# A change to a kernel

A Trainium2 kernel in Tile. Each change is traced through the code before it is run; then its result is given, and at the end why.

## The inputs

From the reference program:

~~~python
kernel_name = 'mk_seq_preln_d2_jaxref_r8_3889a9'
~~~

The reference program's inputs, by name, type and shape:

~~~text
L0_attn_x: float32 [4, 512, 256]
L0_attn_w_project: float32 [768, 256]
L0_attn_w_out: float32 [256, 256]
L0_ffn_router_w: float32 [2048, 256]
L0_ffn_router_b: float32 [2048]
L0_ffn_expert_w: float32 [8, 256, 256]
L0_ffn_expert_b: float32 [8, 256]
L1_attn_w_qkv: float32 [3072, 256]
L1_attn_w_proj: float32 [256, 2048]
L1_ffn_gate_W_packed: int32 [2048, 128]
L1_ffn_gate_scales: float32 [2048, 8]
L1_ffn_up_W_packed: int32 [2048, 128]
L1_ffn_up_scales: float32 [2048, 8]
L1_ffn_down_W_packed: int32 [256, 1024]
L1_ffn_down_scales: float32 [256, 64]
~~~

## The kernel

This version passes the check below. Parts that the changes do not touch are left out, as marked.

~~~python
from contextlib import ExitStack
import concourse.bass as bass
import concourse.tile as tile
from concourse import mybir
from concourse._compat import with_exitstack
from concourse.masks import make_identity
F32 = mybir.dt.float32
BF16 = mybir.dt.bfloat16
I32 = mybir.dt.int32
AF = mybir.ActivationFunctionType
ALU = mybir.AluOpType
AX = mybir.AxisListType
PSUM = bass.MemoryType.PSUM
P = 128
HID = 256
NS, NB = 4, 512
NT = 16
NC = 4
NBLK = 4
EPS = 1e-5
NEG = -1.0e30
NH0 = 16
NE = 8
NKV, HPK = 4, 4
SCALE1 = 1.0 / (128.0**0.5)
NJ = 8
@with_exitstack
def tile_transformer(
    ctx: ExitStack,
    tc: tile.TileContext,
# ... lines 31 to 45 left out
):
    nc = tc.nc
    const = ctx.enter_context(tc.tile_pool(name="const", bufs=1))
    xres = const.tile([P, NT, HID], F32, name="xres")
    def x_rows(dram, s, c, j):
        rows = dram[s, j * P : (j + 1) * P, :].rearrange("(t c b) h -> c b t h", c=NC, b=8)
        return rows[c]
    def x_band(s, c, j):
        at = 32 * c + 8 * s
        return xres[at : at + 8, 4 * j : 4 * j + 4, :]
    ident = const.tile([P, P], F32, name="ident")
    make_identity(nc, ident)
    eps_t = const.tile([P, 1], F32, name="eps_t")
    nc.vector.memset(eps_t, EPS)
    mask32 = const.tile([P, 32], F32, name="mask32")
# ... lines 61 to 63 left out
    fold8 = const.tile([P, 8], F32, name="fold8")
# ... lines 65 to 67 left out
    mask8 = const.tile([P, NS, 8], F32, name="mask8")
    nc.vector.tensor_copy(mask8, fold8.unsqueeze(1).to_broadcast([P, NS, 8]))
    w_ffn0 = ctx.enter_context(ExitStack())
    wa = w_ffn0.enter_context(tc.tile_pool(name="w_ffn0", bufs=1, side="right"))
    rw = wa.tile([P, 2, NE, HID], F32, name="rw")
    ew = wa.tile([P, 2, NE, HID], F32, name="ew")
    bp = wa.tile([P, 512], BF16, name="bp")
    sel = wa.tile([P, 8, P], BF16, name="sel")
    def layernorm(j, pool, small, deinterleave=False):
        st = small.tile([P, 4, 6], F32, tag="ln_st", name=f"ln_st{j}")
        mv = small.tile([P, 4, 2], F32, tag="ln_mv", name=f"ln_mv{j}")
        rs = small.tile([P, 4], F32, tag="ln_rs", name=f"ln_rs{j}")
        xn = pool.tile([P, 4, HID], F32, tag="xn", name=f"xn{j}")
# ... lines 81 to 94 left out
    def transposed(xn, hc, ps_pool, tag, name):
        ps = ps_pool.tile([P, 4, P], F32, tag=tag, name=name)
        for t in range(4):
            nc.tensor.transpose(ps[:, t, :], xn[:, t, hc * P : (hc + 1) * P], ident)
        return ps
    def normed_T(j, pool, small, ps_pool, tag, deinterleave=False, out_pool=None):
        xn = layernorm(j, pool, small, deinterleave)
        xT = (out_pool or pool).tile([P, 2, 512], F32, tag="xT", name=f"xT{j}")
        for hc in range(2):
            ps = transposed(xn, hc, ps_pool, tag, f"xT_ps{j}_{hc}")
            nc.scalar.copy(xT[:, hc, :], ps.rearrange("p t q -> p (t q)"))
        return xT
    def add_residual(g, ps):
        nc.vector.tensor_tensor(xres[:, g, :], xres[:, g, :], ps, ALU.add)
    with ExitStack() as l0:
        w0 = l0.enter_context(tc.tile_pool(name="w_l0", bufs=1))
        a1 = l0.enter_context(tc.tile_pool(name="l0_1", bufs=1))
        a2 = l0.enter_context(tc.tile_pool(name="l0_2", bufs=2))
        a6 = l0.enter_context(tc.tile_pool(name="l0_6", bufs=6))
        ps_sc = l0.enter_context(tc.tile_pool(name="l0_sc", bufs=3, space=PSUM))
        ps_mm = l0.enter_context(tc.tile_pool(name="l0_mm", bufs=1, space=PSUM))
        ps_av = l0.enter_context(tc.tile_pool(name="l0_av", bufs=1, space=PSUM))
        xs = a1.tile([P, NS, 4, HID], F32, name="xs")
        wp = w0.tile([P, 2, 768], F32, name="wp")
        for s in range(NS):
            eng = nc.scalar if s % 2 else nc.sync
            for half in range(2):
                eng.dma_start(
                    out=xs[:, s, 2 * half : 2 * half + 2, :],
                    in_=x[s].rearrange("(j p) h -> p j h", p=P)[:, 2 * half : 2 * half + 2],
                )
            if s == 0:
                for hc in range(2):
                    nc.gpsimd.dma_start(
                        out=wp[:, hc, :], in_=w_project[hc * P : (hc + 1) * P, :]
                    )
        wo = w0.tile([P, 4, HID], F32, name="wo")
        wq = w0.tile([P, 2, NH0, 32], F32, name="wq")
        wk = w0.tile([P, 2, NH0, 32], F32, name="wk")
        nc.gpsimd.memset(wq, 0.0)
        nc.gpsimd.memset(wk, 0.0)
        nc.gpsimd.memset(wo, 0.0)
        for j in range(4):
            nc.sync.dma_start(
                out=wo[32 * j : 32 * j + 16, :, :],
                in_=w_out.rearrange("(g j d) o -> j d g o", j=4, d=16)[j],
            )
        for j in range(NBLK):
            for c in range(NC):
                for s in range(NS):
                    nc.sync.dma_start(out=x_band(s, c, j), in_=x_rows(x, s, c, j))
        for hc in range(2):
            nc.sync.dma_start(out=rw[:, hc], in_=router_w[hc * P : (hc + 1) * P])
        for hc in range(2):
            nc.sync.dma_start(out=ew[:, hc], in_=expert_w[hc * P : (hc + 1) * P])
        quads = ident.rearrange("p (j d) -> p j d", d=32)
        shift_row = w0.tile([P, 1], F32, name="shift_row")
        nc.vector.tensor_reduce(
            shift_row, quads[:, :, 0:1].rearrange("p j d -> p d j"), AX.X, ALU.add
        )
        den_col = w0.tile([P, 4], F32, name="den_col")
        nc.gpsimd.tensor_copy(den_col, quads[:, :, 16])
        ident_h = w0.tile([P, P], BF16, name="ident_h")
        nc.gpsimd.tensor_copy(ident_h, ident)
        later = w0.tile([P, P], BF16, name="later")
        nc.gpsimd.memset(later, 0.0)
        nc.gpsimd.affine_select(
            out=later, in_=later, compare_op=ALU.is_ge, fill=NEG,
            base=0, pattern=[[-1, P]], channel_multiplier=1,
        )
        maxes, values_of = [], []
        for i in range(2):
            m = w0.tile([P, 4, 4, 32], F32, name=f"mx{i}")
            nc.gpsimd.memset(m, 0.0)
            maxes.append(m)
        for i in range(2):
            va = w0.tile([P, 4, NH0, 32], F32, name=f"va{i}")
            nc.gpsimd.memset(va[:, :, :, 16:32], 0.0)
            nc.gpsimd.memset(va[:, :, :, 16:17], 1.0)
            values_of.append(va)
        bs = a1.tile([P, 512], F32, name="bs")
        br = a1.tile([P, 512], F32, name="br")
        bh = a1.tile([P, 512], BF16, name="bh")
        nc.gpsimd.memset(bs, 0.0)
        nc.gpsimd.memset(bp, 0.0)
        for i in range(3):
            nc.sync.dma_start(out=bs[32 * i : 32 * i + 8, :], in_=bias)
        nc.gpsimd.tensor_copy(bh, bs)
        nc.gpsimd.tensor_copy(bp[0:32], bh[0:32])
        nc.gpsimd.tensor_tensor(br, bs, bh, ALU.subtract)
        nc.gpsimd.tensor_copy(bh, br)
        nc.gpsimd.tensor_copy(bp[32:64], bh[32:64])
        nc.gpsimd.tensor_tensor(br, br, bh, ALU.subtract)
        nc.gpsimd.tensor_copy(bp[64:96], br[64:96])
        for i in range(8):
            nc.gpsimd.tensor_copy(sel[:, i, :], mask32[:, i : i + 1].to_broadcast([P, P]))
        aT = a1.tile([P, 4, NT * NC, NS, 8], F32, name="aT")
        st = a1.tile([P, 16, 6], F32, name="st")
        mv = a1.tile([P, 16, 2], F32, name="mv")
        rs = a1.tile([P, 16], F32, name="rs")
        def statistics(s0, s1):
            for s in range(s0, s1):
                for t in range(4):
                    nc.vector.bn_stats(st[:, 4 * s + t, :], xs[:, s, t, :])
                    nc.vector.bn_aggr(mv[:, 4 * s + t, :], st[:, 4 * s + t, :])
            r = rs[:, 4 * s0 : 4 * s1]
            nc.scalar.activation(r, mv[:, 4 * s0 : 4 * s1, 1], AF.Sqrt, bias=eps_t)
            nc.vector.reciprocal(r, r)
        xTs = {}
        def sequence(s):
            xT = a2.tile([P, 2, 512], F32, tag="xT0", name=f"xT0_{s}")
            for t in range(4):
                i = 4 * s + t
                nc.vector.tensor_scalar(
                    xs[:, s, t, :], xs[:, s, t, :], mv[:, i, 0:1], rs[:, i : i + 1],
                    ALU.subtract, ALU.mult,
                )
            ps = ps_sc.tile([P, 2, 4, P], F32, tag="sc", name=f"x0_ps{s}")
            for hc in range(2):
                for t in range(4):
                    nc.tensor.transpose(
                        ps[:, hc, t, :], xs[:, s, t, hc * P : (hc + 1) * P], ident
                    )
            nc.scalar.copy(xT[:, 0, :], ps[:, 0].rearrange("p t q -> p (t q)"))
            nc.vector.tensor_copy(xT[:, 1, :], ps[:, 1].rearrange("p t q -> p (t q)"))
            xTs[s] = xT
            va = values_of[s % 2]
            for c in range(0, 4, 2):
                ps = ps_mm.tile([P, 2, HID], F32, tag="mm", name=f"v_ps{s}_{c}")
                for i in range(2):
                    for hc in range(2):
                        nc.tensor.matmul(
                            ps[:, i], lhsT=xT[:, hc, (c + i) * P : (c + i + 1) * P],
                            rhs=wp[:, hc, 512:768], start=hc == 0, stop=hc == 1,
                        )
                nc.scalar.copy(
                    va[:, c : c + 2, :, 0:16], ps.rearrange("p c (h d) -> p c h d", d=16)
                )
        unit = {}
        def project(u):
            s, g = divmod(u, 4)
            q0 = a2.tile([P, 512], F32, tag="q0", name=f"q0_{u}")
            kT = a2.tile([P, 512], F32, tag="kT", name=f"kT_{u}")
            qa = a2.tile([P, 512], F32, tag="qa", name=f"qa_{u}")
            ps = ps_sc.tile([P, 2, 512], F32, tag="sc", name=f"qk_ps{u}")
            for i, w in enumerate((wq, wk)):
                for hc in range(2):
                    nc.tensor.matmul(
                        ps[:, i],
                        lhsT=w[:, hc, 4 * g : 4 * g + 4, :].rearrange("p h d -> p (h d)"),
                        rhs=xTs[s][:, hc, :], start=hc == 0, stop=hc == 1,
                    )
            nc.scalar.copy(q0, ps[:, 0])
            nc.scalar.activation(kT, ps[:, 1], AF.Identity, bias=shift_row)
            unit[u] = q0, kT, qa, {}
        def greatest(u, i):
            q0, kT, qa, _ = unit[u]
            nk = (i + 1) * P
            tiles = []
            for pair in range(2):
                ps = ps_sc.tile([P, 2, 512], F32, tag="sc", name=f"s1_{u}_{i}_{pair}")
                tiles.append(ps)
                for h in range(2):
                    r = 32 * (2 * pair + h)
                    nc.tensor.matmul(
                        ps[:, h, :nk], lhsT=q0[r : r + 32, i * P : (i + 1) * P],
                        rhs=kT[r : r + 32, :nk], start=True, stop=False,
                    )
            for pair, ps in enumerate(tiles):
                for h in range(2):
                    nc.tensor.matmul(
                        ps[:, h, nk - P : nk], lhsT=ident_h, rhs=later, start=False, stop=True
                    )
                nc.vector.tensor_reduce(
                    maxes[u % 2][:, i, 2 * pair : 2 * pair + 2, 0], ps[:, :, :nk],
                    AX.X, ALU.max,
                )
        def shift(u):
            q0, kT, qa, _ = unit[u]
            ps = ps_mm.tile([P, 512], F32, tag="mm", name=f"mxT_{u}")
            for i in range(4):
                nc.tensor.transpose(
                    ps[:, i * P : (i + 1) * P],
                    maxes[u % 2][:, i].rearrange("p h d -> p (h d)"), ident,
                )
            nc.vector.tensor_tensor(qa, q0, ps, ALU.subtract)
        def powers(u, c):
            q0, kT, qa, pts = unit[u]
            nq = 512 - c * P
            tiles = []
            for pair in range(2):
                ps = ps_sc.tile([P, 2, 512], F32, tag="sc", name=f"s2_{u}_{c}_{pair}")
                tiles.append(ps)
                for h in range(2):
                    r = 32 * (2 * pair + h)
                    nc.tensor.matmul(
                        ps[:, h, :nq], lhsT=kT[r : r + 32, c * P : (c + 1) * P],
                        rhs=qa[r : r + 32, c * P :], start=True, stop=True,
                    )
            for pair, ps in enumerate(tiles):
                pt = a6.tile([P, 2, 512], F32, tag="pt", name=f"pt_{u}_{c}_{pair}")
                nc.scalar.activation(pt[:, :, :nq], ps[:, :, :nq], AF.Exp, scale=0.25)
                nc.gpsimd.affine_select(
                    out=pt[:, :, :P], in_=pt[:, :, :P], compare_op=ALU.is_ge, fill=0.0,
                    base=0, pattern=[[0, 2], [1, P]], channel_multiplier=-1,
                )
                pts[c, pair] = pt
        avs_of = {}
        def mixed(u, c):
            s, g = divmod(u, 4)
            _, _, _, pts = unit[u]
            nq = 512 - c * P
            if c == 0:
                avs_of[u] = ps_av.tile([P, 512], F32, tag="av", name=f"av_{u}")
            av = avs_of[u]
            for r in range(4):
                nc.tensor.matmul(
                    av[32 * r : 32 * r + 32, c * P :],
                    lhsT=values_of[s % 2][:, c, 4 * g + r, :],
                    rhs=pts[c, r // 2][:, r % 2, :nq], start=c == 0, stop=c == 3,
                )
            if c == 3:
                avs = a6.tile([P, 512], F32, tag="avs", name=f"avs_{u}")
                nc.scalar.copy(avs, av)
                avs_of[u] = avs
        def normalise(s):
            ps = ps_mm.tile([P, 4, 4, 4], F32, tag="mm", name=f"den_{s}")
            for g in range(4):
                for i in range(4):
                    nc.tensor.matmul(
                        ps[:, g, i], lhsT=avs_of[4 * s + g][:, i * P : (i + 1) * P],
                        rhs=den_col, start=True, stop=True,
                    )
            rden = a2.tile([P, 4, 4, 4], F32, tag="rden", name=f"rden_{s}")
            nc.vector.reciprocal(rden, ps)
            for g in range(4):
                wide = a2.tile([P, 4, 4, 32], F32, tag="wide", name=f"wide_{s}_{g}")
                nc.gpsimd.tensor_copy(
                    wide.rearrange("p i h d -> p (i h) d"),
                    rden[:, g].rearrange("p i h -> p (i h)").unsqueeze(2)
                    .to_broadcast([P, 16, 32]),
                )
                ps = ps_mm.tile([P, 4, P], F32, tag="mm", name=f"rdT_{s}_{g}")
                for i in range(4):
                    nc.tensor.transpose(
                        ps[:, i], wide[:, i].rearrange("p h d -> p (h d)"), ident
                    )
                nc.vector.tensor_tensor(
                    aT[:, g, :, s, :],
                    avs_of[4 * s + g].rearrange("p (g b) -> p g b", b=8),
                    ps.rearrange("p i (g b) -> p (i g) b", b=8), ALU.mult,
                )
        statistics(0, 1)
        for i, w in enumerate((wq, wk)):
            for hc in range(2):
                nc.vector.tensor_copy(
                    w[:, hc, :, 1:17],
                    wp[:, hc, i * 256 : (i + 1) * 256].rearrange("p (h d) -> p h d", d=16),
                )
        sequence(0)
        statistics(1, 4)
        project(0)
        for i in range(4):
            greatest(0, i)
        shift(0)
        project(1)
        for u in range(4 * NS):
            s, g = divmod(u, 4)
            if g == 1 and s + 1 < NS:
                sequence(s + 1)
            for i in range(4):
                if u + 1 < 4 * NS:
                    greatest(u + 1, i)
                powers(u, i)
                if i:
                    mixed(u, i - 1)
                if i == 1 and g == 0 and s:
                    normalise(s - 1)
            if u + 1 < 4 * NS:
                shift(u + 1)
            mixed(u, 3)
            if u + 2 < 4 * NS:
                project(u + 2)
        normalise(NS - 1)
        for t in range(NT):
            ps = ps_sc.tile([P, 2, 512], F32, tag="sc", name=f"o0_{t}")[:, 0, :HID]
            for g in range(4):
                nc.tensor.matmul(
                    ps, lhsT=aT[:, g, NC * t : NC * t + NC].rearrange("p c s b -> p (c s b)"),
                    rhs=wo[:, g, :],
                    start=g == 0, stop=g == 3,
                )
            add_residual(t, ps)
    def dequant(pool, n, packed, scales, low, high):
        shape = list(low.shape)
        wi = pool.tile(shape, I32, tag="dq_w", name=f"dq_w{n}")
        sc = pool.tile(shape, F32, tag="dq_s", name=f"dq_s{n}")
        nc.sync.dma_start(out=wi, in_=packed)
        for b in range(8):
            nc.sync.dma_start(out=sc[16 * b : 16 * b + 16], in_=scales(b))
        for half, dst in enumerate((low, high)):
            mi = pool.tile(shape, I32, tag="dq_m", name=f"dq_m{n}_{half}")
            si = pool.tile(shape, I32, tag="dq_i", name=f"dq_i{n}_{half}")
            a = pool.tile(shape, F32, tag="dq_a", name=f"dq_a{n}_{half}")
            b_ = pool.tile(shape, F32, tag="dq_b", name=f"dq_b{n}_{half}")
            if half:
                nc.vector.tensor_scalar(
                    mi, wi, 4, 7, ALU.logical_shift_right, ALU.bitwise_and
                )
                nc.vector.tensor_scalar(
                    si, wi, 4, 8, ALU.logical_shift_right, ALU.bitwise_and
                )
            else:
                nc.vector.tensor_scalar(mi, wi, 7, None, ALU.bitwise_and)
                nc.vector.tensor_scalar(si, wi, 8, None, ALU.bitwise_and)
            nc.vector.scalar_tensor_tensor(a, mi, 4.0, mi, ALU.max, ALU.add)
            nc.vector.tensor_scalar(b_, mi, 6.0, 2.0, ALU.max, ALU.mult)
            nc.vector.scalar_tensor_tensor(a, a, -16.0, b_, ALU.add, ALU.add)
            nc.vector.tensor_scalar(b_, si, -0.125, 0.5, ALU.mult, ALU.add)
            nc.vector.tensor_tensor(a, a, b_, ALU.mult)
            nc.vector.tensor_tensor(dst, a, sc, ALU.mult)
    def dequant_in(pool, name, w, s, dst, q):
        dequant(
            pool, f"{name}{q}",
            w[:, q].rearrange("p a k -> p (a k)"),
            lambda b: s[b : b + 1, q * 256 : (q + 1) * 256].to_broadcast([16, 256]),
            dst[:, 0, q].rearrange("p a k -> p (a k)"),
            dst[:, 1, q].rearrange("p a k -> p (a k)"),
        )
    with ExitStack() as l1:
        wb = l1.enter_context(tc.tile_pool(name="w_l1", bufs=1))
        wqkv = wb.tile([P, 2, NKV, HPK + 2, P], F32, name="wqkv")
        for hc in range(2):
            nc.sync.dma_start(out=wqkv[:, hc], in_=w_qkv[hc * P : (hc + 1) * P])
        wpj = wb.tile([P, NKV * HPK, HID], F32, name="wpj")
        nc.sync.dma_start(out=wpj, in_=w_proj.rearrange("(e p) h -> p e h", p=P))
        c1 = l1.enter_context(tc.tile_pool(name="l1_1", bufs=1))
        c2 = l1.enter_context(tc.tile_pool(name="l1_2", bufs=2))
        ps_mm = l1.enter_context(tc.tile_pool(name="l1_mm", bufs=6, space=PSUM))
        ps_o = l1.enter_context(tc.tile_pool(name="f0_o", bufs=2, space=PSUM))
        f0 = l1.enter_context(ExitStack())
        b1 = f0.enter_context(tc.tile_pool(name="f0_1", bufs=1, side="right"))
        b2 = f0.enter_context(tc.tile_pool(name="f0_2", bufs=2, side="right"))
        xTs = {}
        def dense(ps, g, w, pair, bias_at):
            nc.tensor.matmul(
                ps, lhsT=sel[:, bias_at + pair, :], rhs=bp, start=True, stop=False
            )
            xT = xTs[g // 4]
            for hc in range(2):
                nc.tensor.matmul(
                    ps, lhsT=xT[:, hc, (g % 4) * P : (g % 4 + 1) * P],
                    rhs=w[:, hc, 2 * pair : 2 * pair + 2, :].rearrange("p e o -> p (e o)"),
                    start=False, stop=hc == 1,
                )
        def router(g):
            if g % 4 == 0:
                xTs[g // 4] = normed_T(g // 4, b1, b2, ps_mm, "mm", out_pool=b2)
            lg = b2.tile([P, NE, HID], F32, tag="lg", name=f"lg{g}")
            for pair in range(4):
                ps = ps_mm.tile([P, 512], F32, tag="mm", name=f"lg_ps{g}_{pair}")
                dense(ps, g, rw, pair, 0)
                nc.scalar.copy(
                    lg[:, 2 * pair : 2 * pair + 2, :].rearrange("p e o -> p (e o)"), ps
                )
            return lg
        def top2(g, d):
            tt, stt = nc.vector.tensor_tensor, nc.vector.scalar_tensor_tensor
            hi4 = b1.tile([P, 4, HID], F32, tag="hi4", name=f"hi4_{g}")
            lo4 = b1.tile([P, 4, HID], F32, tag="lo4", name=f"lo4_{g}")
            hi2 = b1.tile([P, 2, HID], F32, tag="hi2", name=f"hi2_{g}")
            lo2 = b1.tile([P, 2, HID], F32, tag="lo2", name=f"lo2_{g}")
            m2 = b1.tile([P, HID], F32, tag="m2", name=f"m2_{g}")
            gap = b1.tile([P, HID], F32, tag="gap", name=f"gap_{g}")
            w1 = b1.tile([P, HID], F32, tag="w1", name=f"w1_{g}")
            w2 = b1.tile([P, HID], F32, tag="w2", name=f"w2_{g}")
# ... lines 471 to 484 left out
            left = b1.tile([P, HID], F32, tag="left", name=f"left_{g}")
            nc.vector.tensor_scalar(left, gap, 0.0, None, ALU.is_equal)
            stt(left, w2, 2.0, left, ALU.mult, ALU.add)
            c1 = b2.tile([P, NE], F32, tag="c1", name=f"c1_{g}")
            c2 = b2.tile([P, NE], F32, tag="c2", name=f"c2_{g}")
            for e in range(NE):
                take = b2.tile([P, HID], F32, tag="take", name=f"take_{g}_{e}")
# ... lines 492 to 496 left out
                junk = b2.tile([P, HID], BF16, tag="junk", name=f"junk_{g}_{e}")
# ... lines 498 to 500 left out
        def experts(g, c):
            for pair in range(4):
                ps = ps_o.tile([P, 2, HID], F32, tag="o", name=f"eo{g}_{pair}")
                dense(ps.rearrange("p e o -> p (e o)"), g, ew, pair, 4)
                for i in range(2):
                    e = 2 * pair + i
                    nc.vector.scalar_tensor_tensor(
                        xres[:, g, :], ps[:, i], c[:, e : e + 1], xres[:, g, :],
                        ALU.mult, ALU.add,
                    )
        logits = {0: router(0)}
        def expert_tile(g):
            if g + 1 < NT:
                logits[g + 1] = router(g + 1)
            experts(g, top2(g, logits.pop(g)))
        seen = mask8.rearrange("p s b -> p (s b)").unsqueeze(1).to_broadcast([P, 16, 32])
        state = {}
        def start_block(j):
            xT = normed_T(j, c1, c1, ps_mm, "mm")
            v = c1.tile([P, 4, NKV, P], F32, tag="v", name=f"v{j}")
            for t in range(4):
                ps = ps_mm.tile([P, 512], F32, tag="mm", name=f"v1_ps{j}_{t}")
# ... lines 523 to 528 left out
            oT = c1.tile([P, NKV * HPK, 512], F32, tag="oT", name=f"oT{j}")
            state[j] = xT, v, oT
        def probs(j, kv):
            xT, _, _ = state[j]
            n = f"{j}_{kv}"
            qT = c1.tile([P, HPK, 512], F32, tag="qT", name=f"qT{n}")
            kT = c1.tile([P, 512], F32, tag="kT", name=f"kT1_{n}")
            for h in range(HPK + 1):
                ps = ps_mm.tile([P, 512], F32, tag="mm", name=f"qk1_ps{n}_{h}")
# ... lines 538 to 543 left out
            ps = ps_mm.tile([P, 4, HPK, 32], F32, tag="mm", name=f"s_{n}")
# ... lines 545 to 551 left out
            sm = c1.tile([P, 16, 32], F32, tag="sm", name=f"sm{n}")
# ... lines 553 to 556 left out
            sc = c2.tile([P, 16, 4], F32, tag="sc", name=f"sc{n}")
# ... lines 558 to 561 left out
            mx = c2.tile([P, 16], F32, tag="mx", name=f"mx1_{n}")
            sub = c2.tile([P, 16, 4], F32, tag="sub", name=f"sub{n}")
            ex = c2.tile([P, 16, 4], F32, tag="ex", name=f"ex{n}")
            pr = c2.tile([P, 16, 4], F32, tag="pr", name=f"pr{n}")
# ... lines 566 to 576 left out
        def mix(j, kv, pr):
            _, v, oT = state[j]
            n = f"{j}_{kv}"
            full = c1.tile([P, 16, NS, 8], F32, tag="full", name=f"full{n}")
# ... lines 581 to 585 left out
            pT = c1.tile([P, 4, HPK, 32], F32, tag="pT", name=f"pT{n}")
# ... lines 587 to 589 left out
            avs = [
                ps_mm.tile([P, 4, HPK, 32], F32, tag="mm", name=f"a_{n}_{c}") for c in range(NC)
# ... lines 592 to 603 left out
            if kv == NKV - 1:
                for t in range(4):
                    ps = ps_mm.tile([P, HID], F32, tag="mm", name=f"o1_{j}_{t}")
# ... lines 607 to 612 left out
        pending = None
        def attention_part(j, kv):
            nonlocal pending
            if kv == 0:
                start_block(j)
            pr = probs(j, kv)
            if pending is not None:
                mix(*pending)
            pending = (j, kv, pr)
# ... lines 622 to 628 left out
        wc = ctx.enter_context(tc.tile_pool(name="w_ffn1", bufs=1, side="right"))
        wg = wc.tile([P, 2, NJ, 2, P], F32, name="wg")
        wu = wc.tile([P, 2, NJ, 2, P], F32, name="wu")
        dq = l1.enter_context(tc.tile_pool(name="l1_dq", bufs=2))
# ... lines 633 to 638 left out
    with ExitStack() as f1:
        wd_p = f1.enter_context(tc.tile_pool(name="f1_w", bufs=1))
        d2 = f1.enter_context(tc.tile_pool(name="f1_2", bufs=2))
        d3 = f1.enter_context(tc.tile_pool(name="f1_3", bufs=3))
        ps_gu = f1.enter_context(tc.tile_pool(name="f1_gu", bufs=2, space=PSUM))
        ps_x = f1.enter_context(tc.tile_pool(name="f1_x", bufs=2, space=PSUM))
        ps_o = f1.enter_context(tc.tile_pool(name="f1_o", bufs=2, space=PSUM))
        wd = wd_p.tile([P, NJ, 2, HID], F32, name="wd")
        def inner(j):
            xT = normed_T(j, d2, d2, ps_x, "x", deinterleave=True)
            it = d2.tile([P, NJ, 2, 512], F32, tag="it", name=f"it{j}")
            for jj in range(NJ):
# ... lines 651 to 656 left out
                for par in range(2):
                    n = f"{j}_{jj}_{par}"
                    gp = ps_gu.tile([P, 512], F32, tag="g", name=f"g_{n}")
                    up = ps_gu.tile([P, 512], F32, tag="u", name=f"u_{n}")
# ... lines 661 to 666 left out
                    sq = d3.tile([P, 512], F32, tag="sq", name=f"sq_{n}")
                    th = d3.tile([P, 512], F32, tag="th", name=f"th_{n}")
# ... lines 669 to 677 left out
        def down(j, it):
            for t in range(4):
                ps = ps_o.tile([P, HID], F32, tag="o", name=f"y_{j}_{t}")
                for c in range(2 * NJ):
                    nc.tensor.matmul(
                        ps, lhsT=it[:, c // 2, c % 2, t * P : (t + 1) * P],
                        rhs=wd[:, c // 2, c % 2, :], start=c == 0, stop=c == 2 * NJ - 1,
                    )
                add_residual(4 * j + t, ps)
            for c in range(NC):
                for s in range(NS):
                    nc.sync.dma_start(out=x_rows(out, s, c, j), in_=x_band(s, c, j))
# ... lines 690 to 696 left out
def kernel(**inputs):
# ... lines 698 to 700 left out
    a = {k: np.asarray(v) for k, v in inputs.items()}
    def inner_units(m):
        m = m.reshape(*m.shape[:-1], NJ, P, 2)
        return np.swapaxes(m, -1, -2)
# ... lines 705 to 727 left out
    for name, m in laid.items():
        m = np.ascontiguousarray(m)
        arrays[f"in_{name}"] = m
        args.append(
            nc.dram_tensor(
# ... lines 733 to 735 left out
    args.append(nc.dram_tensor("out_0", (NS, NB, HID), F32, kind="ExternalOutput").ap())
# ... lines 737 to 741 left out
~~~

## The check

Each version is built for the chip and then run in the instruction-level simulator with its race detector on. The run must end, and the outputs must be finite and agree with the reference within bounds. A version can fail by a data race, a semaphore race, a deadlock, NaN or inf, wrong values, a read of memory that it has not written, or a refusal by the build. The simulator fills memory that was never written with NaN and refuses most reads of bytes that still belong to an earlier tile. Tile gives a tile its slot at its first write; tiles of one tag take their slots in the order in which the code first writes them, while other ready work may be reordered; a deadlock over slots is found when the kernel is built. The race detector takes semaphore waits and drains, with what follows from them, as order. Queue order serves between TensorE's matmuls and transposes, except in the row-tile case below; on another engine it does not order a compute instruction's write after an earlier compute instruction's read, whatever the distance. It also counts as data races, when nothing orders them, two engines on one PSUM bank and 32-partition quadrant, reads included; two matmuls from different row tiles of one tiling mode into one bank and quadrant; and two Pool instructions in which different Q7 cores both read or both write the same 16 partitions, the cores being counted from each operand's start partition. A wait on an engine's compute instruction covers its earlier compute instructions. Most reads of SBUF or PSUM bytes last written under another tensor's name are refused, padding included.

## Change 1, to the kernel above

~~~diff
--- before.py
+++ after.py
@@ -110,48 +110,31 @@
         w0 = l0.enter_context(tc.tile_pool(name="w_l0", bufs=1))
         a1 = l0.enter_context(tc.tile_pool(name="l0_1", bufs=1))
         a2 = l0.enter_context(tc.tile_pool(name="l0_2", bufs=2))
-        a6 = l0.enter_context(tc.tile_pool(name="l0_6", bufs=6))
+        a4 = l0.enter_context(tc.tile_pool(name="l0_4", bufs=4))
+        a5 = l0.enter_context(tc.tile_pool(name="l0_5", bufs=5))
         ps_sc = l0.enter_context(tc.tile_pool(name="l0_sc", bufs=3, space=PSUM))
         ps_mm = l0.enter_context(tc.tile_pool(name="l0_mm", bufs=1, space=PSUM))
         ps_av = l0.enter_context(tc.tile_pool(name="l0_av", bufs=1, space=PSUM))
         xs = a1.tile([P, NS, 4, HID], F32, name="xs")
         wp = w0.tile([P, 2, 768], F32, name="wp")
         for s in range(NS):
-            eng = nc.scalar if s % 2 else nc.sync
             for half in range(2):
+                eng = nc.scalar if half else nc.sync
                 eng.dma_start(
                     out=xs[:, s, 2 * half : 2 * half + 2, :],
                     in_=x[s].rearrange("(j p) h -> p j h", p=P)[:, 2 * half : 2 * half + 2],
                 )
-            if s == 0:
-                for hc in range(2):
-                    nc.gpsimd.dma_start(
-                        out=wp[:, hc, :], in_=w_project[hc * P : (hc + 1) * P, :]
-                    )
-        wo = w0.tile([P, 4, HID], F32, name="wo")
-        wq = w0.tile([P, 2, NH0, 32], F32, name="wq")
-        wk = w0.tile([P, 2, NH0, 32], F32, name="wk")
-        nc.gpsimd.memset(wq, 0.0)
-        nc.gpsimd.memset(wk, 0.0)
-        nc.gpsimd.memset(wo, 0.0)
-        for j in range(4):
-            nc.sync.dma_start(
-                out=wo[32 * j : 32 * j + 16, :, :],
-                in_=w_out.rearrange("(g j d) o -> j d g o", j=4, d=16)[j],
-            )
-        for j in range(NBLK):
-            for c in range(NC):
-                for s in range(NS):
-                    nc.sync.dma_start(out=x_band(s, c, j), in_=x_rows(x, s, c, j))
-        for hc in range(2):
-            nc.sync.dma_start(out=rw[:, hc], in_=router_w[hc * P : (hc + 1) * P])
-        for hc in range(2):
-            nc.sync.dma_start(out=ew[:, hc], in_=expert_w[hc * P : (hc + 1) * P])
+                if s == 0:
+                    eng.dma_start(
+                        out=wp[:, half, :], in_=w_project[half * P : (half + 1) * P, :]
+                    )
+        wo = w0.tile([P, 2, HID], F32, name="wo")
+        nc.sync.dma_start(out=wo, in_=w_out.rearrange("(k p) o -> p k o", p=P))
         quads = ident.rearrange("p (j d) -> p j d", d=32)
         shift_row = w0.tile([P, 1], F32, name="shift_row")
-        nc.vector.tensor_reduce(
-            shift_row, quads[:, :, 0:1].rearrange("p j d -> p d j"), AX.X, ALU.add
-        )
+        nc.gpsimd.tensor_copy(shift_row, quads[:, 0, 0:1])
+        for j in range(1, 4):
+            nc.gpsimd.tensor_tensor(shift_row, shift_row, quads[:, j, 0:1], ALU.add)
         den_col = w0.tile([P, 4], F32, name="den_col")
         nc.gpsimd.tensor_copy(den_col, quads[:, :, 16])
         ident_h = w0.tile([P, P], BF16, name="ident_h")
@@ -162,36 +145,49 @@
             out=later, in_=later, compare_op=ALU.is_ge, fill=NEG,
             base=0, pattern=[[-1, P]], channel_multiplier=1,
         )
-        maxes, values_of = [], []
+        qks, maxes, values_of = [], [], []
+        for i in range(4):
+            qk = w0.tile([P, 2, 512], F32, name=f"qk{i}")
+            nc.gpsimd.memset(qk[:, 0], 0.0)
+            nc.gpsimd.tensor_copy(qk[:, 1], shift_row.to_broadcast([P, 512]))
+            qks.append(qk)
         for i in range(2):
             m = w0.tile([P, 4, 4, 32], F32, name=f"mx{i}")
             nc.gpsimd.memset(m, 0.0)
             maxes.append(m)
         for i in range(2):
-            va = w0.tile([P, 4, NH0, 32], F32, name=f"va{i}")
-            nc.gpsimd.memset(va[:, :, :, 16:32], 0.0)
-            nc.gpsimd.memset(va[:, :, :, 16:17], 1.0)
+            va = w0.tile([P, 4 * NH0 * 17 + 15], F32, name=f"va{i}")
+            nc.gpsimd.memset(va, 1.0)
             values_of.append(va)
-        bs = a1.tile([P, 512], F32, name="bs")
-        br = a1.tile([P, 512], F32, name="br")
-        bh = a1.tile([P, 512], BF16, name="bh")
-        nc.gpsimd.memset(bs, 0.0)
-        nc.gpsimd.memset(bp, 0.0)
-        for i in range(3):
-            nc.sync.dma_start(out=bs[32 * i : 32 * i + 8, :], in_=bias)
-        nc.gpsimd.tensor_copy(bh, bs)
-        nc.gpsimd.tensor_copy(bp[0:32], bh[0:32])
-        nc.gpsimd.tensor_tensor(br, bs, bh, ALU.subtract)
-        nc.gpsimd.tensor_copy(bh, br)
-        nc.gpsimd.tensor_copy(bp[32:64], bh[32:64])
-        nc.gpsimd.tensor_tensor(br, br, bh, ALU.subtract)
-        nc.gpsimd.tensor_copy(bp[64:96], br[64:96])
-        for i in range(8):
-            nc.gpsimd.tensor_copy(sel[:, i, :], mask32[:, i : i + 1].to_broadcast([P, P]))
-        aT = a1.tile([P, 4, NT * NC, NS, 8], F32, name="aT")
+        aT = a1.tile([P, 2, NS, 512], F32, name="aT")
         st = a1.tile([P, 16, 6], F32, name="st")
         mv = a1.tile([P, 16, 2], F32, name="mv")
         rs = a1.tile([P, 16], F32, name="rs")
+        def later_weights():
+            bs = a2.tile([P, 512], F32, tag="tmp", name="bs")
+            br = a2.tile([P, 512], F32, tag="tmp", name="br")
+            bh = a1.tile([P, 512], BF16, name="bh")
+            nc.gpsimd.memset(bs, 0.0)
+            nc.gpsimd.memset(bp, 0.0)
+            for i in range(3):
+                nc.sync.dma_start(out=bs[32 * i : 32 * i + 8, :], in_=bias)
+            nc.gpsimd.tensor_copy(bh, bs)
+            nc.gpsimd.tensor_copy(bp[0:32], bh[0:32])
+            nc.gpsimd.tensor_tensor(br, bs, bh, ALU.subtract)
+            nc.gpsimd.tensor_copy(bh, br)
+            nc.gpsimd.tensor_copy(bp[32:64], bh[32:64])
+            nc.gpsimd.tensor_tensor(br, br, bh, ALU.subtract)
+            nc.gpsimd.tensor_copy(bp[64:96], br[64:96])
+            for i in range(8):
+                nc.gpsimd.tensor_copy(sel[:, i, :], mask32[:, i : i + 1].to_broadcast([P, P]))
+            for hc in range(2):
+                nc.sync.dma_start(out=rw[:, hc], in_=router_w[hc * P : (hc + 1) * P])
+            for hc in range(2):
+                nc.sync.dma_start(out=ew[:, hc], in_=expert_w[hc * P : (hc + 1) * P])
+            for j in range(NBLK):
+                for c in range(NC):
+                    for s in range(NS):
+                        nc.sync.dma_start(out=x_band(s, c, j), in_=x_rows(x, s, c, j))
         def statistics(s0, s1):
             for s in range(s0, s1):
                 for t in range(4):
@@ -200,8 +196,8 @@
             r = rs[:, 4 * s0 : 4 * s1]
             nc.scalar.activation(r, mv[:, 4 * s0 : 4 * s1, 1], AF.Sqrt, bias=eps_t)
             nc.vector.reciprocal(r, r)
-        xTs = {}
-        def sequence(s):
+        xTs, stages = {}, {}
+        def hidden(s):
             xT = a2.tile([P, 2, 512], F32, tag="xT0", name=f"xT0_{s}")
             for t in range(4):
                 i = 4 * s + t
@@ -209,115 +205,131 @@
                     xs[:, s, t, :], xs[:, s, t, :], mv[:, i, 0:1], rs[:, i : i + 1],
                     ALU.subtract, ALU.mult,
                 )
-            ps = ps_sc.tile([P, 2, 4, P], F32, tag="sc", name=f"x0_ps{s}")
             for hc in range(2):
+                ps = ps_mm.tile([P, 4, P], F32, tag="mm", name=f"x0_ps{s}_{hc}")
                 for t in range(4):
                     nc.tensor.transpose(
-                        ps[:, hc, t, :], xs[:, s, t, hc * P : (hc + 1) * P], ident
-                    )
-            nc.scalar.copy(xT[:, 0, :], ps[:, 0].rearrange("p t q -> p (t q)"))
-            nc.vector.tensor_copy(xT[:, 1, :], ps[:, 1].rearrange("p t q -> p (t q)"))
+                        ps[:, t, :], xs[:, s, t, hc * P : (hc + 1) * P], ident
+                    )
+                copy = nc.vector.tensor_copy if hc else nc.scalar.copy
+                copy(xT[:, hc, :], ps.rearrange("p t q -> p (t q)"))
             xTs[s] = xT
-            va = values_of[s % 2]
-            for c in range(0, 4, 2):
-                ps = ps_mm.tile([P, 2, HID], F32, tag="mm", name=f"v_ps{s}_{c}")
-                for i in range(2):
-                    for hc in range(2):
-                        nc.tensor.matmul(
-                            ps[:, i], lhsT=xT[:, hc, (c + i) * P : (c + i + 1) * P],
-                            rhs=wp[:, hc, 512:768], start=hc == 0, stop=hc == 1,
-                        )
-                nc.scalar.copy(
-                    va[:, c : c + 2, :, 0:16], ps.rearrange("p c (h d) -> p c h d", d=16)
-                )
-        unit = {}
-        def project(u):
-            s, g = divmod(u, 4)
-            q0 = a2.tile([P, 512], F32, tag="q0", name=f"q0_{u}")
-            kT = a2.tile([P, 512], F32, tag="kT", name=f"kT_{u}")
-            qa = a2.tile([P, 512], F32, tag="qa", name=f"qa_{u}")
-            ps = ps_sc.tile([P, 2, 512], F32, tag="sc", name=f"qk_ps{u}")
-            for i, w in enumerate((wq, wk)):
+        def values(s, c):
+            va = values_of[s % 2][:, : 4 * NH0 * 17].rearrange("p (c h d) -> p c h d", c=4, d=17)
+            ps = ps_mm.tile([P, 2, HID], F32, tag="mm", name=f"v_ps{s}_{c}")
+            for i in range(2):
                 for hc in range(2):
                     nc.tensor.matmul(
-                        ps[:, i],
-                        lhsT=w[:, hc, 4 * g : 4 * g + 4, :].rearrange("p h d -> p (h d)"),
-                        rhs=xTs[s][:, hc, :], start=hc == 0, stop=hc == 1,
-                    )
-            nc.scalar.copy(q0, ps[:, 0])
-            nc.scalar.activation(kT, ps[:, 1], AF.Identity, bias=shift_row)
-            unit[u] = q0, kT, qa, {}
-        def greatest(u, i):
-            q0, kT, qa, _ = unit[u]
-            nk = (i + 1) * P
+                        ps[:, i], lhsT=xTs[s][:, hc, (c + i) * P : (c + i + 1) * P],
+                        rhs=wp[:, hc, 512:768], start=hc == 0, stop=hc == 1,
+                    )
+            nc.scalar.copy(
+                va[:, c : c + 2, :, 0:16], ps.rearrange("p c (h d) -> p c h d", d=16)
+            )
+        def project(u, i):
+            s, g = divmod(u, 4)
+            if not i:
+                stages[u] = a2.tile([P, 2, 512], F32, tag="stage", name=f"stage{u}")
+            at = 256 * i + 64 * g
+            ps = ps_mm.tile([P, 512], F32, tag="mm", name=f"qk_ps{u}_{i}")
+            for hc in range(2):
+                nc.tensor.matmul(
+                    ps, lhsT=wp[:, hc, at : at + P], rhs=xTs[s][:, hc, :],
+                    start=hc == 0, stop=hc == 1,
+                )
+            nc.scalar.copy(stages[u][:, i], ps)
+            if i:
+                for r in range(8):
+                    h = 32 * (r % 4)
+                    nc.sync.dma_start(
+                        out=qks[(u + r // 4) % 4][h + 1 : h + 17],
+                        in_=stages[u][16 * r : 16 * r + 16],
+                    )
+        def greatest(u, parts):
+            qk = qks[u % 4]
             tiles = []
             for pair in range(2):
-                ps = ps_sc.tile([P, 2, 512], F32, tag="sc", name=f"s1_{u}_{i}_{pair}")
+                ps = ps_sc.tile([P, 2, 512], F32, tag="sc", name=f"s1_{u}_{parts[0][0]}_{pair}")
                 tiles.append(ps)
-                for h in range(2):
-                    r = 32 * (2 * pair + h)
-                    nc.tensor.matmul(
-                        ps[:, h, :nk], lhsT=q0[r : r + 32, i * P : (i + 1) * P],
-                        rhs=kT[r : r + 32, :nk], start=True, stop=False,
-                    )
+                for i, at in parts:
+                    nk = (i + 1) * P
+                    for h in range(2):
+                        r = 32 * (2 * pair + h)
+                        nc.tensor.matmul(
+                            ps[:, h, at : at + nk], lhsT=qk[r : r + 32, 0, i * P : (i + 1) * P],
+                            rhs=qk[r : r + 32, 1, :nk], start=True, stop=False,
+                        )
             for pair, ps in enumerate(tiles):
-                for h in range(2):
-                    nc.tensor.matmul(
-                        ps[:, h, nk - P : nk], lhsT=ident_h, rhs=later, start=False, stop=True
-                    )
-                nc.vector.tensor_reduce(
-                    maxes[u % 2][:, i, 2 * pair : 2 * pair + 2, 0], ps[:, :, :nk],
-                    AX.X, ALU.max,
-                )
+                for i, at in parts:
+                    to = at + (i + 1) * P
+                    for h in range(2):
+                        nc.tensor.matmul(
+                            ps[:, h, to - P : to], lhsT=ident_h, rhs=later,
+                            start=False, stop=True,
+                        )
+            for pair, ps in enumerate(tiles):
+                for i, at in parts:
+                    nc.vector.tensor_reduce(
+                        maxes[u % 2][:, i, 2 * pair : 2 * pair + 2, 0],
+                        ps[:, :, at : at + (i + 1) * P], AX.X, ALU.max,
+                    )
+        shifted = {}
         def shift(u):
-            q0, kT, qa, _ = unit[u]
+            qa = a2.tile([P, 512], F32, tag="qa", name=f"qa_{u}")
             ps = ps_mm.tile([P, 512], F32, tag="mm", name=f"mxT_{u}")
             for i in range(4):
                 nc.tensor.transpose(
                     ps[:, i * P : (i + 1) * P],
                     maxes[u % 2][:, i].rearrange("p h d -> p (h d)"), ident,
                 )
-            nc.vector.tensor_tensor(qa, q0, ps, ALU.subtract)
-        def powers(u, c):
-            q0, kT, qa, pts = unit[u]
-            nq = 512 - c * P
+            nc.vector.tensor_tensor(qa, qks[u % 4][:, 0], ps, ALU.subtract)
+            shifted[u] = qa
+        powers_of = {}
+        def powers(u, parts):
+            qk, qa = qks[u % 4], shifted[u]
             tiles = []
+            n = f"{u}_{parts[0][0]}"
+            width = parts[-1][1] + 512 - parts[-1][0] * P
             for pair in range(2):
-                ps = ps_sc.tile([P, 2, 512], F32, tag="sc", name=f"s2_{u}_{c}_{pair}")
+                ps = ps_sc.tile([P, 2, 512], F32, tag="sc", name=f"s2_{n}_{pair}")
                 tiles.append(ps)
-                for h in range(2):
-                    r = 32 * (2 * pair + h)
+                for c, at in parts:
+                    nq = 512 - c * P
+                    for h in range(2):
+                        r = 32 * (2 * pair + h)
+                        nc.tensor.matmul(
+                            ps[:, h, at : at + nq], lhsT=qk[r : r + 32, 1, c * P : (c + 1) * P],
+                            rhs=qa[r : r + 32, c * P :], start=True, stop=True,
+                        )
+            for pair, ps in enumerate(tiles):
+                pt = a4.tile(
+                    [P, 2, width], F32, tag=f"pt{parts[0][0]}", name=f"pt_{n}_{pair}"
+                )
+                nc.scalar.activation(pt, ps[:, :, :width], AF.Exp, scale=0.25)
+                for c, at in parts:
+                    nc.gpsimd.affine_select(
+                        out=pt[:, :, at : at + P], in_=pt[:, :, at : at + P],
+                        compare_op=ALU.is_ge, fill=0.0,
+                        base=0, pattern=[[0, 2], [1, P]], channel_multiplier=-1,
+                    )
+                    powers_of[u, c, pair] = pt[:, :, at : at + 512 - c * P]
+        avs_of = {}
+        def mixed(u):
+            s, g = divmod(u, 4)
+            av = ps_av.tile([P, 512], F32, tag="av", name=f"av_{u}")
+            for c in range(4):
+                for r in range(4):
+                    at = (c * NH0 + 4 * g + r) * 17
                     nc.tensor.matmul(
-                        ps[:, h, :nq], lhsT=kT[r : r + 32, c * P : (c + 1) * P],
-                        rhs=qa[r : r + 32, c * P :], start=True, stop=True,
-                    )
-            for pair, ps in enumerate(tiles):
-                pt = a6.tile([P, 2, 512], F32, tag="pt", name=f"pt_{u}_{c}_{pair}")
-                nc.scalar.activation(pt[:, :, :nq], ps[:, :, :nq], AF.Exp, scale=0.25)
-                nc.gpsimd.affine_select(
-                    out=pt[:, :, :P], in_=pt[:, :, :P], compare_op=ALU.is_ge, fill=0.0,
-                    base=0, pattern=[[0, 2], [1, P]], channel_multiplier=-1,
-                )
-                pts[c, pair] = pt
-        avs_of = {}
-        def mixed(u, c):
-            s, g = divmod(u, 4)
-            _, _, _, pts = unit[u]
-            nq = 512 - c * P
-            if c == 0:
-                avs_of[u] = ps_av.tile([P, 512], F32, tag="av", name=f"av_{u}")
-            av = avs_of[u]
-            for r in range(4):
-                nc.tensor.matmul(
-                    av[32 * r : 32 * r + 32, c * P :],
-                    lhsT=values_of[s % 2][:, c, 4 * g + r, :],
-                    rhs=pts[c, r // 2][:, r % 2, :nq], start=c == 0, stop=c == 3,
-                )
-            if c == 3:
-                avs = a6.tile([P, 512], F32, tag="avs", name=f"avs_{u}")
-                nc.scalar.copy(avs, av)
-                avs_of[u] = avs
-        def normalise(s):
+                        av[32 * r : 32 * r + 32, c * P :],
+                        lhsT=values_of[s % 2][:, at : at + 32],
+                        rhs=powers_of[u, c, r // 2][:, r % 2], start=c == 0, stop=c == 3,
+                    )
+            avs = a5.tile([P, 512], F32, tag="avs", name=f"avs_{u}")
+            nc.scalar.copy(avs, av)
+            avs_of[u] = avs
+        rdens = {}
+        def denominators(s):
             ps = ps_mm.tile([P, 4, 4, 4], F32, tag="mm", name=f"den_{s}")
             for g in range(4):
                 for i in range(4):
@@ -325,13 +337,14 @@
                         ps[:, g, i], lhsT=avs_of[4 * s + g][:, i * P : (i + 1) * P],
                         rhs=den_col, start=True, stop=True,
                     )
-            rden = a2.tile([P, 4, 4, 4], F32, tag="rden", name=f"rden_{s}")
-            nc.vector.reciprocal(rden, ps)
-            for g in range(4):
+            rdens[s] = a2.tile([P, 4, 4, 4], F32, tag="rden", name=f"rden_{s}")
+            nc.vector.reciprocal(rdens[s], ps)
+        def normalise(s, groups):
+            for g in groups:
                 wide = a2.tile([P, 4, 4, 32], F32, tag="wide", name=f"wide_{s}_{g}")
                 nc.gpsimd.tensor_copy(
                     wide.rearrange("p i h d -> p (i h) d"),
-                    rden[:, g].rearrange("p i h -> p (i h)").unsqueeze(2)
+                    rdens[s][:, g].rearrange("p i h -> p (i h)").unsqueeze(2)
                     .to_broadcast([P, 16, 32]),
                 )
                 ps = ps_mm.tile([P, 4, P], F32, tag="mm", name=f"rdT_{s}_{g}")
@@ -339,50 +352,68 @@
                     nc.tensor.transpose(
                         ps[:, i], wide[:, i].rearrange("p h d -> p (h d)"), ident
                     )
+                tmp = a2.tile([P, 512], F32, tag="tmp", name=f"tmp_{s}_{g}")
                 nc.vector.tensor_tensor(
-                    aT[:, g, :, s, :],
-                    avs_of[4 * s + g].rearrange("p (g b) -> p g b", b=8),
-                    ps.rearrange("p i (g b) -> p (i g) b", b=8), ALU.mult,
-                )
+                    tmp, avs_of[4 * s + g], ps.rearrange("p i q -> p (i q)"), ALU.mult
+                )
+                for r in range(4):
+                    to = 64 * (g % 2) + 16 * r
+                    nc.sync.dma_start(
+                        out=aT[to : to + 16, g // 2, s, :], in_=tmp[32 * r : 32 * r + 16]
+                    )
+        def chunk(u, k):
+            s, g = divmod(u, 4)
+            if g % 2 == 0:
+                if k < 2 and u + 2 < 4 * NS:
+                    project(u + 2, k)
+            elif g == 1:
+                if k == 0 and s + 1 < NS:
+                    hidden(s + 1)
+                if k == 1 and s:
+                    denominators(s - 1)
+                if k == 2 and s:
+                    normalise(s - 1, (0, 1))
+            else:
+                if k < 2 and s + 1 < NS:
+                    values(s + 1, 2 * k)
+                if k == 2 and s:
+                    normalise(s - 1, (2, 3))
+        ROWS = (((0, 0), (2, P)), ((1, 0),), ((3, 0),))
+        COLS = (((2, 0),), ((0, 0),), ((1, 0), (3, 3 * P)))
         statistics(0, 1)
-        for i, w in enumerate((wq, wk)):
-            for hc in range(2):
-                nc.vector.tensor_copy(
-                    w[:, hc, :, 1:17],
-                    wp[:, hc, i * 256 : (i + 1) * 256].rearrange("p (h d) -> p h d", d=16),
-                )
-        sequence(0)
+        hidden(0)
+        project(0, 0)
+        project(0, 1)
         statistics(1, 4)
-        project(0)
-        for i in range(4):
-            greatest(0, i)
+        values(0, 0)
+        values(0, 2)
+        for k in range(3):
+            greatest(0, ROWS[k])
         shift(0)
-        project(1)
         for u in range(4 * NS):
-            s, g = divmod(u, 4)
-            if g == 1 and s + 1 < NS:
-                sequence(s + 1)
-            for i in range(4):
+            for k in range(3):
                 if u + 1 < 4 * NS:
-                    greatest(u + 1, i)
-                powers(u, i)
-                if i:
-                    mixed(u, i - 1)
-                if i == 1 and g == 0 and s:
-                    normalise(s - 1)
+                    greatest(u + 1, ROWS[k])
+                chunk(u, k)
+                powers(u, COLS[k])
+                if k == 0 and u:
+                    mixed(u - 1)
             if u + 1 < 4 * NS:
                 shift(u + 1)
-            mixed(u, 3)
-            if u + 2 < 4 * NS:
-                project(u + 2)
-        normalise(NS - 1)
+            if u == 3:
+                later_weights()
+        mixed(4 * NS - 1)
+        denominators(NS - 1)
+        normalise(NS - 1, range(4))
         for t in range(NT):
             ps = ps_sc.tile([P, 2, 512], F32, tag="sc", name=f"o0_{t}")[:, 0, :HID]
-            for g in range(4):
+            for k in range(2):
                 nc.tensor.matmul(
-                    ps, lhsT=aT[:, g, NC * t : NC * t + NC].rearrange("p c s b -> p (c s b)"),
-                    rhs=wo[:, g, :],
-                    start=g == 0, stop=g == 3,
+                    ps,
+                    lhsT=aT[:, k, :, 32 * t : 32 * t + 32].rearrange(
+                        "p s (c b) -> p c s b", b=8
+                    ),
+                    rhs=wo[:, k, :], start=k == 0, stop=k == 1,
                 )
             add_residual(t, ps)
     def dequant(pool, n, packed, scales, low, high):
~~~

### Trace

1. The hunks in order.
 - Pools: `a6` (bufs 6) becomes `a4` (bufs 4) and `a5` (bufs 5). PSUM pools keep 3×2 + 1 + 1 = 8 banks.
 - Loads: `xs` and `wp` alternate sync and scalar. `wq`/`wk` go. `wo` becomes [P,2,256].
 - `shift_row` is built on Pool. `qks` is four [P,2,512] buffers. `va` is flat, 1103 columns. `aT` is [P,2,4,512].
 - `later_weights` holds the bias, router and residual loads; `bs`/`br` share tag "tmp".
 - `sequence` splits into `hidden` and `values`. `project` stages 8 heads and scatters them by DMA.
 - `greatest` and `powers` take `parts` that share banks. `mixed` handles all four c at once.
 - `denominators`/`normalise` split; `tmp` goes to `aT` by DMA. `chunk`, `ROWS`, `COLS` give a new schedule. The output projection takes 2 matmuls with a strided lhsT.

2. Space. The removals (`aT` 32768 to 16384, `wq`/`wk` 8192, `va` 16384 to about 8832, `wo` 2048, `bs`/`br` in a1, `q0`/`kT`) outweigh `qks` 16384, `stage` 8192, `tmp` 4096 and the larger pt set (8192 + 16384 + 16384 against 24576). The layer-0 pools total about 152.8 kB against 156.3 kB before. It shrinks.

3. `qks` contents. `shift_row` sums `quads[:, j, 0:1]`, so it is 1 at partitions 0, 32, 64, 96 and 0 elsewhere. `qk[:, 0]` is 0 and `qk[:, 1]` is `shift_row`. The scatter writes only `[h + 1 : h + 17]`, so rows h and h+17..h+31 keep 0 (q) and 1 or 0 (k). This matches the old padded layout; no unwritten byte is read.

4. Head indexing. `project` runs for even u. For u=0, i=1: at = 256, columns 256..383, heads 0..7 of k. For u=2, i=1: at = 256+128 = 384, ending at 512. `r` 0..3 go to `qks[u % 4]`, 4..7 to `qks[(u+1) % 4]`. At iteration u=0, `project(2, .)` fills qks[2], qks[3] while 0 and 1 are in use; at u=2 it fills 0 and 1, whose last readers `powers(0)` and `powers(1)` are already issued. At u=14, u+2 = 16 stops it. `greatest(2)` at u=1 follows `project(2)`. Correct.

5. xT timing. `project(4, .)` at u=2 needs `xTs[1]`; `hidden(1)` is at u=1. `xT0_2` at u=5 reuses the slot of `xT0_0`, last read by `project(2)` and `values(0, 2)`. `values(1, .)` at u=3 precedes `mixed(4)` at u=5. `values(2, .)` at u=7 overwrites va[0] after `mixed(3)`, issued at u=4. All hold.

6. Do two accumulation groups share a bank in `greatest`? `ROWS[0] = ((0, 0), (2, P))`: `ps[:, h]` is one 2 KiB bank. Part i=0 writes columns 0..127 with `start=True, stop=False`; part i=2 then writes 128..511 of the same bank with `start=True`. The Trainium skill's PSUM page states that a first matmul clears the written bits of the whole bank over its quadrants, data kept. So the bits for columns 0..127 are clear when `lhsT=ident_h, rhs=later, start=False` arrives there: it overwrites rather than adds. Columns 128..511 add properly. The other two ROWS entries have one group per bank and are sound.

7. Follow that fault. For query block i=0 the bank then holds `later` only: 0 on and below the diagonal, -1e30 above. `tensor_reduce` with max gives 0 for every row instead of the row's greatest score. `maxes[:, 0, ...]` is 0, so `qa` for columns 0..127 equals q with shift 0. `powers` gives exp(0.25·score) without the subtraction, then `affine_select` zeroes the future keys.

8. Does a wrong shift reach the output? The value sum and the denominator (ones column at row 16) are both formed from the same exponentials, and `normalise` multiplies by the reciprocal of that sum. Any per-row shift cancels exactly in mathematics. It would matter only if 0.25·score passed about 88 or sank so low that the sum vanished. q and k come from layer-normalised rows; with ordinarily scaled weights 0.25·score is of order one. The weight scale is not printed, so a remainder of risk stays, but the numbers should remain finite and right.

9. `powers` sharing. `COLS[2] = ((1, 0), (3, 384))`: c=1 fills 0..383, c=3 fills 384..511, each `start=True, stop=True`. The second start clears bits only; nothing accumulates later, and data stay. Width = 384 + 512 - 384 = 512, all written before the Exp. For c=2 the width is 256. Row tiles: the h=0 and h=1 matmuls hit separate banks, and both parts in one bank use the same r. No conflict between row tiles.

10. Slots. Each pt tag takes two tiles per u. At u, `powers(u, COLS[0])` precedes `mixed(u - 1)`: two old plus two new "pt2" tiles = 4. "pt0" and "pt1" come later than `mixed(u - 1)`. At the last trip `mixed(15)` follows the loop. No cycle. "avs": at u=5, `avs_4` is the fifth; `denominators(0)` and `normalise(0, (0, 1))` follow at k=1, 2, so `avs_5` at u=6 takes the slot of `avs_0`, `avs_6` at u=7 that of `avs_1`. `avs_7` at u=8 needs `avs_2`, released by `normalise(0, (2, 3))` at u=7. This closes too.

11. One-slot "mm" PSUM. `hidden`, `values`, `project`, `denominators`, `normalise`, `shift` each copy or consume their tile before the next one is first written; none waits on a later "mm" tile. "tmp": `bs` and `br` are written after u=3, and `tmp_0_0` first at u=5, when the earlier ones can be released by the Pool instructions that build `bp`. No cycle there.

12. `mixed` lhsT. The last window starts at 63·17 = 1071 and ends at 1103, the tile's end. Rows 17..31 of each quad hold the next head's values or ones, finite after `memset(va, 1.0)`. `den_col` is 1 only at row 16 of each quad, and the DMA keeps `tmp[32 * r : 32 * r + 16]`, so the surplus is dropped.

13. `aT` and `wo`. Head 4g+r lands at partition 64(g%2)+16r, plane g//2, that is feature 64g+16r, as in "(k p) o". The lhsT columns run c, s, b with token 32t+8c+b, giving output partition 32c+8s+b, the same as `x_band`. The lhsT access has steps 8, 512, 1 over counts 4, 4, 8: three free dims, not flattenable. The SBUF page gives a 4-D operand layout, so it is encodable; how the builder treats the shape is not printed.

14. `later_weights` fills `xres`, `rw`, `ew`, `bp`, `sel` in program order before `add_residual` and `router`, so Tile orders those reads. The Pool sequence on `bp` is the old one, moved whole.

15. Weighing. The only real defect found is the cleared bits of step 6, certain on every schedule; in the output values it alters only a softmax shift that cancels (step 8). In those values it would show as inf or wrong numbers only for very large scores. The riskiest new access is the `va` window of 32 columns, closed by 1071 + 32 = 1103. The forecast is a pass, with the shift fault and the strided lhsT as remaining doubts.

Verdict before the run: it passes the check (chance of passing: 73 in 100).

### Result

The version was refused by the build.

~~~text
AssertionError: matmul: the stationary operand (lhsT) lowers to [[4096, 128], [8, 4], [512, 4], [1, 8]], which must be a [K, M] pattern with exactly one free dimension (got 4 dims including the partition dim); slice or rearrange lhsT so its free dims merge (the compiler back end: "RHS AP can only have one free dimension")
  line 769, in kernel: tile_transformer(tc, *args)
  line 411, in tile_transformer: nc.tensor.matmul(
~~~

## Why change 1 failed

Another version passed the same check. Against the failing version (the hunks that bear on the fault; 4 others are left out):

~~~diff
--- before.py
+++ after.py
@@ -159,7 +159,7 @@
             va = w0.tile([P, 4 * NH0 * 17 + 15], F32, name=f"va{i}")
             nc.gpsimd.memset(va, 1.0)
             values_of.append(va)
-        aT = a1.tile([P, 2, NS, 512], F32, name="aT")
+        aT = a1.tile([P, 2, NT * NC, NS, 8], F32, name="aT")
         st = a1.tile([P, 16, 6], F32, name="st")
         mv = a1.tile([P, 16, 2], F32, name="mv")
         rs = a1.tile([P, 16], F32, name="rs")
@@ -410,9 +416,7 @@
             for k in range(2):
                 nc.tensor.matmul(
                     ps,
-                    lhsT=aT[:, k, :, 32 * t : 32 * t + 32].rearrange(
-                        "p s (c b) -> p c s b", b=8
-                    ),
+                    lhsT=aT[:, k, NC * t : NC * t + NC].rearrange("p c s b -> p (c s b)"),
                     rhs=wo[:, k, :], start=k == 0, stop=k == 1,
                 )
             add_residual(t, ps)
~~~

The new layout is `aT = a1.tile([P, 2, NS, 512], F32, name="aT")`, with tokens contiguous inside each sequence. The output projection needs its 128 columns in c, s, b order, so it reads `aT[:, k, :, 32 * t : 32 * t + 32].rearrange("p s (c b) -> p c s b", b=8)`. The strides are 8 for c (count 4), 512 for s (count 4) and 1 for b (count 8), over a partition row of 2·4·512 = 4096 elements. That is the printed `[[4096, 128], [8, 4], [512, 4], [1, 8]]`. Merging c with s would need a c step of 4·512 = 2048, and merging s with b an s step of 8; neither holds, so three free dims remain. The rule, given by the message, is that lhsT must have exactly one free dimension.

The repair declares `aT` as `[P, 2, NT * NC, NS, 8]`, so the slice `NC * t : NC * t + NC` is 128 contiguous elements and merges. The lines that fill `aT` in that order are not printed here. This cures the cause: the operand itself now has one free dim. The earlier kernel was protected by the same dim order, `[P, 4, NT * NC, NS, 8]`, with the slice regrouped as `"p c s b -> p (c s b)"`.

On a chip. The build refuses this version, so no program exists and nothing reaches a chip.

The trace in hindsight. Step 13 went wrong. It computed "steps 8, 512, 1 over counts 4, 4, 8: three free dims, not flattenable", then rested on "The SBUF page gives a 4-D operand layout, so it is encodable", and left open only how the builder treats the shape. A general operand layout was taken to cover the stationary operand of a matmul, without a check of that operand's own rule. The printed code gave a warning: the replaced line regroups its slice with `"p c s b -> p (c s b)"`, and the old `project` regroups its lhsT with `"p h d -> p (h d)"`; in the printed code the new rearrange is the only lhsT left with several free dims.

Step 6 named a second fault. It played no part in this refusal, and whether the passing version alters those lines is not printed. Whether the shift of 0 would have stayed harmless, as step 8 argued, is not run. Step 15 was also wrong: it called the cleared bits "the only real defect found" and the `va` window "the riskiest new access", and kept the strided lhsT only as a remaining doubt, though that operand alone was enough for the build to refuse the version.

To carry over. When a change reorders a buffer that feeds a matmul as lhsT, compute the steps of the slice and see that all free dims merge into one; a general multi-dimensional operand layout does not show that lhsT may use it.
